# A change to a kernel

A Trainium2 kernel in raw Bass. Each change is traced through the code before it is run; then its result is given, and at the end why.

## The inputs

From the reference program:

~~~python
kernel_name = 'mk_hybrid_d2_jaxref_r8_c460b9'
~~~

The reference program's inputs, by name, type and shape:

~~~text
L0_attn_a_x: float32 [1, 2048, 256]
L0_attn_a_Wq: float32 [256, 256]
L0_attn_a_Wk: float32 [256, 256]
L0_attn_a_Wv: float32 [256, 256]
L0_attn_a_Wo: float32 [256, 256]
L0_attn_b_Wq: float32 [256, 256]
L0_attn_b_Wk: float32 [256, 256]
L0_attn_b_Wv: float32 [256, 256]
L0_attn_b_Wo: float32 [256, 256]
L0_ffn_w_gate: float32 [1024, 256]
L0_ffn_w_up: float32 [1024, 256]
L0_ffn_w_down: float32 [256, 1024]
L1_attn_a_W_attn: float32 [256, 768]
L1_attn_a_W_proj: float32 [256, 256]
L1_attn_a_lambda_q1: float32 [256]
L1_attn_a_lambda_k1: float32 [256]
L1_attn_a_lambda_q2: float32 [256]
L1_attn_a_lambda_k2: float32 [256]
L1_attn_b_Wkv: float32 [256, 64]
L1_attn_b_Wkup: float32 [64, 256]
L1_attn_b_Wvup: float32 [64, 256]
L1_attn_b_Wq: float32 [256, 256]
L1_attn_b_Wqr: float32 [256, 64]
L1_attn_b_Wkr: float32 [64, 64]
L1_attn_b_Wo: float32 [256, 256]
L1_ffn_weight: float32 [256, 256]
L1_ffn_scale: float32 [256]
~~~

## The kernel

This version passes the check below. Parts that the changes do not touch are left out, as marked.

~~~python
from contextlib import ExitStack
import numpy as np
import concourse.bass as bass
from concourse import mybir
F32 = mybir.dt.float32
F32R = mybir.dt.float32r
BF16 = mybir.dt.bfloat16
I32 = mybir.dt.int32
ALU = mybir.AluOpType
ACT = mybir.ActivationFunctionType
AX = mybir.AxisListType
P = 128
T, D, HID = 2048, 256, 1024
H, DH = 16, 16
NB = T // P
CH = 512
NC = T // CH
BPC = CH // P
KD = D // P
# ... lines 20 to 25 stand in the diff
ROPE = 64
LATENT = 64
LN_EPS = 1e-5
EPS = 1e-7
LOWEST = -3.0e38
# ... lines 31 to 33 left out
LAG = 2
SETS = 3
# ... lines 36 to 42 stand in the diff
    def next(self):
        self.k += 1
        return self.base + self.k
# ... lines 46 to 73 stand in the diff
        self.max_rows_in = s("max_rows_in")
        self.rope_in = s("rope_in")
        self.slot_ready = s("slot_ready")
        self.slot_free = s("slot_free")
        self.neg_ready = s("neg_ready")
        self.rows_high = s("rows_high")
        self.shift_exp = s("shift_exp")
        self.rest_ready = s("rest_ready")
        self.rest_used = s("rest_used")
        self.score_ready = s("score_ready")
        self.exp_done = s("exp_done")
        self.mask_done = s("mask_done")
# ... lines 86 to 163 stand in the diff
    ctx = ExitStack()
    with ctx:
        def sb(name, shape, dt=F32):
            return ctx.enter_context(nc.sbuf_tensor(name, shape, dt))
        def sem(name):
            return ctx.enter_context(nc.semaphore(name))
        def sb_at(name, shape, dt, offset):
            return nc.alloc_sbuf_tensor_at(name, shape, dt, offset=offset)
        def next_offset():
            return (nc.sbuf_base + 31) // 32 * 32
# ... lines 174 to 181 stand in the diff
        k_at = next_offset()
        KR = sb("KR", [P, 2 * NP * T], F32R)
        KF = sb_at("KF", [P, 2 * NP * T], F32, k_at)
        PF = sb("PF", [P, SETS * HG * CH])
        PT = PF[:].rearrange("p (u j t) -> p u j t", u=SETS, j=HG)
        wa_at = next_offset()
        WA = sb("WA", [P, 6144])
        RQ = sb_at("RQ", [P, 2, T], F32R, wa_at)
        wb_at = next_offset()
        WB = sb("WB", [P, 4096])
        RK = sb_at("RK", [P, 2, T], F32R, wb_at)
        WC = sb("WC", [P, 3072])
        MASK = sb("MASK", [P, CH], BF16)
        JUNK = sb("JUNK", [P, BPC * D], BF16)
        OS = sb("OS", [P, CH])
        IDF = sb("IDF", [P, P])
# ... lines 198 to 204 left out
        MX = sb("MX", [P, NC, 2 * NP * BPC])
        MRH = sb("MRH", [2 * NP * BPC, P], F32R)
        MRL = sb("MRL", [2 * NP * BPC, P], F32R)
        EM = sb("EM", [P, 2, BPC, HG])
# ... lines 209 to 217 left out
        PS = ctx.enter_context(nc.psum_tensor("PS", [P, 8 * CH], F32))
        bank = lambda b, n=CH, o=0: PS[:, b * CH + o:b * CH + o + n]
# ... lines 220 to 230 left out
        FS = PF[:, 0:(NB - 1) * D].rearrange("p (b d) -> p b d", d=D)
        TRI = PF[:, (NB - 1) * D:(NB - 1) * D + P]
        ONES = PF[:, (NB - 1) * D + P:NB * D]
        VREST = [WC[:, BPC * D * c:BPC * D * (c + 1)].rearrange("p (b d) -> p b d", d=D) for c in range(NC - 1)]
# ... lines 235 to 261 left out
        L0 = Layer("a", True, True, False, sem)
        L1 = Layer("b", False, False, False, sem)
        L2 = Layer("c", True, False, True, sem)
# ... lines 265 to 276 left out
        const_ready = sem("const_ready")
        gp = sem("gp")
        d_ready, d_free = sem("d_ready"), sem("d_free")
        a_ready, a_free = sem("a_ready"), sem("a_free")
# ... lines 281 to 286 left out
        fs_ready = sem("fs_ready")
# ... lines 288 to 298 left out
        ar_in = [sem(f"ar_in{i}") for i in range(AR_RING)]
# ... lines 300 to 311 left out
        PROJ = {"p0": (L0, W0, T ** -0.5), "p1": (L1, W1A, None), "p2": (L2, W2, (DH + ROPE) ** -0.5)}
# ... lines 313 to 316 left out
        D_COUNT, A_COUNT, HT_AT = {}, {}, []
        NORM_OF = {}
        d_total, a_total = 0, 0
        for kind, steps in PROGRAM:
# ... lines 321 to 339 left out
        ar_place, ar_use = [], []
        for n, (tb, _, _, _) in enumerate(L2.tiles):
# ... lines 342 to 348 stand in the diff
        ROPE_DMAS = 16 * 8
        PARTS_ORDER = [("q", 0), ("q", 1), ("k", 0), ("k", 1)]
        N_CONST = 9
        ROPE_PARTS = ((0, 0), (0, 1), (1, 0))
        passed = {n: sem(f"passed_{n}") for n in ("sp", "pool", "dve")}
        def settled(name, engine):
            engine.sem_inc(passed[name], 1)
        @block.sync
        def _(sp):
# ... lines 358 to 396 left out
            def load_stacks(L, group, parity, t=slice(0, T), pieces=range(3)):
                for n in pieces:
                    for dst, w, i in ((QR, "q", (0, 0, 1)[n]), (KR, "k", (0, 1, 0)[n])):
                        x = scr[L.name, w][i, bass.ds(group * (HG * DH), HG * DH), t].rearrange("(q h d) t -> h d q t", q=NP, h=2)
                        for h in range(2):
                            rows = slice(HALF * h + n * DH, HALF * h + (n + 1) * DH)
                            y = dst[rows, bass.ds(parity * (NP * T), NP * T)].bitcast(F32)
                            sp.dma_start(y.rearrange("d (q t) -> d q t", q=NP)[:, :, t], x[h]).then_inc(L.stack_in, 16)
# ... lines 405 to 411 left out
            def max_rows(L, parity, c, ring):
                sp.wait_ge(L.slot_free, ring)
                settled("sp", sp)
                for i, src in enumerate((MRH, MRL)):
                    for x in range(2 * NP):
                        h, q = x // NP, x % NP
                        row = HALF * h + SROWS + i
                        dst = QR[row:row + 1, bass.ds(parity * (NP * T) + (q * T + c * CH), CH)].bitcast(F32)
# ... lines 420 to 440 stand in the diff
                t = slice(c * CH, (c + 1) * CH)
                for n in pieces:
                    dst, w, i = ((RQ, "q", 0), (RK, "k", 0), (RQ, "q", 1), (RK, "k", 1))[n]
                    for h in range(2):
                        sp.dma_start(dst[HALF * h:HALF * (h + 1), i, t].bitcast(F32), scr_r[w][i, :, t]).then_inc(L.rope_in, 16)
# ... lines 446 to 454 left out
            def attention(L):
                if not L.rope:
                    parts_in_dram(L, NC - 1)
                load_chunk(L, NC - 1)
                if L.name == "b":
                    sp.wait_ge(d_free, D_COUNT["B"])
                    sp.dma_start(W1A["o"], km(a["proj"])).then_inc(wo1_in, 16)
                if L.rope:
                    half = NP * T
                    sp.dma_start(KR[SROWS:KROWS, half:2 * half].bitcast(F32), KR[SROWS:KROWS, 0:half].bitcast(F32)).then_inc(L.ones_in, 16)
                    for i in range(NC):
                        sp.wait_ge(ar_out[i], 16 * ar_place.count(i))
                    for n in range(AR_RING):
# ... lines 468 to 488 stand in the diff
                            sp.dma_start(dst, src).then_inc(w2_in, 16)
                        half = ROPE // 2
                        for i in range(2):
                            for h in range(2):
                                o = half * (h if i == 0 else 1 - h)
                                dst = slice(o, o + half)
                                src = slice(half * h, half * (h + 1))
                                sp.dma_start(WQR[i][:, :, dst], km(a["qr"])[:, :, src]).then_inc(w2_in, 16)
                                sp.dma_start(WKR[i][:, dst], a["kr"][:, src]).then_inc(w2_in, 16)
                    continue
                for k, c, d0, a0 in steps:
                    if (k, c) == ("p1", 0):
# ... lines 501 to 507 stand in the diff
                        project(k, c, d0)
                    if k == "ar":
# ... lines 510 to 516 left out
        def _(pool):
# ... lines 518 to 523 left out
            def constant(ins):
                ins.then_inc(const_ready, 1)
                pool.wait_ge(const_ready, consts.next())
# ... lines 527 to 532 left out
            for rows in (slice(0, HALF), slice(HALF, P)):
# ... lines 534 to 537 left out
                link(g_.memset(MKP[rows], 0.0))
                ins = g_.affine_select(out=MKP[rows], in_=MKP[rows], compare_op=ALU.is_ge, fill=LOWEST, base=0,
# ... lines 540 to 546 stand in the diff
            constant(g_.affine_select(out=ZLAST[:], in_=ZLAST[:], compare_op=ALU.is_ge, fill=LOWEST, base=P - 2,
                                      pattern=[[0, 1]], channel_multiplier=-1))
            link(g_.memset(KR[HALF // 2:HALF, :].bitcast(F32), 1.0))
            constant(g_.memset(KR[HALF + HALF // 2:P, :].bitcast(F32), 1.0))
            def suffixes():
                pool.wait_ge(a_free, rest_a0)
                link(g_.memset(TRI, 1.0))
# ... lines 554 to 591 stand in the diff
                    if L.zeros:
# ... lines 593 to 601 stand in the diff
                        pool.wait_ge(w1_in, 16)
                        half = D // 2
                        for n, w in enumerate(("q", "k")):
                            for i in range(2):
                                dst = W1A[w].rearrange("p k (h i d) -> p k h i d", i=2, d=DH // 2)[:, :, :, i, :]
# ... lines 607 to 611 left out
        def _(pe):
# ... lines 613 to 741 left out
            def rest_products():
                for n in range(NB // 2):
                    x = a_bank()
                    for i in range(2):
                        b = 2 * n + i
                        dst = bank(x, D, i * D)
# ... lines 748 to 759 stand in the diff
                        pe.wait_ge(L.slot_free, slots[h][1])
                    ins = mm(bank(slots[h][0], w), QR[rows, t0 + tb * P:t0 + (tb + 1) * P], KR[rows, t0 + s0:t0 + s0 + w],
                             start=True, stop=not masked)
                    if not masked:
                        ins.then_inc(L.slot_ready, 1)
                if masked:
                    for r in range(2):
                        for h in range(2):
                            rows = slice(HALF * h, HALF * (h + 1))
# ... lines 769 to 777 stand in the diff
                            n = ring.next()
# ... lines 779 to 816 stand in the diff
                            ins = mm(dst[h], KR[rows, t0 + sb_ * P:t0 + (sb_ + 1) * P], QR[rows, t0 + c * CH + off:t0 + (c + 1) * CH],
                                     start=True, stop=not L.rope)
                            if not L.rope:
                                ins.then_inc(L.score_ready, 1)
                        if L.rope:
                            for r in range(len(ROPE_PARTS)):
                                for h in range(2):
                                    ins = rope_product(dst[h], h, RK, sb_ * P, P, RQ, c * CH + off, CH - off, r, start=False)
                                    if r == len(ROPE_PARTS) - 1:
# ... lines 826 to 857 stand in the diff
            norm_of = {}
            for kind, steps in PROGRAM:
# ... lines 860 to 877 left out
        def _(act):
# ... lines 879 to 881 left out
            def take(dst, src_of, scale=1.0, rows=P):
                n = na.next() - 1
                act.wait_ge(a_ready, n + 1)
                src = src_of(4 + n % 4)
                if scale == 1.0:
                    return sc.copy(dst, src)
                return sc.mul(dst, src, scale)
# ... lines 889 to 897 left out
            def main(k, c, d0, a0):
# ... lines 899 to 917 left out
                if k in ("p0", "p1", "p2"):
                    L, W, scale = PROJ[k]
                    for i, (w, e) in enumerate(PARTS_ORDER):
# ... lines 921 to 927 left out
                        sc.activation(STG[:, n % 2, 0, :].bitcast(F32R), bank((d0 + i) % 4), ACT.Copy, scale=factor).then_inc(high_ready, 1)
                    if L.rope:
                        for _ in "qk":
                            n = parts.next() - 1
# ... lines 932 to 940 stand in the diff
                        act.wait_ge(d_ready, d0 + 2 * m + 1)
                        if n > 2:
                            act.wait_ge(d_free, gates[n - 3])
                        gates.append(d0 + 2 * m + 1)
                        sc.activation(TH[:, n % 2, :], bank((d0 + 2 * m) % 4), ACT.Tanh, scale=0.5).then_inc(tanh_ready, 1)
# ... lines 946 to 949 left out
            def norm_copies(c):
                for k in range(KD):
                    take(HT[:, c, k, :], bank).then_inc(a_free, 1)
            gates = []
            for kind, steps in PROGRAM:
# ... lines 955 to 984 stand in the diff
                    main(k, c, d0, a0)
# ... lines 986 to 989 left out
        def _(dve):
# ... lines 991 to 1036 left out
            def main(k, c, d0, a0):
# ... lines 1038 to 1107 left out
                if k in ("hyp", "hypout"):
# ... lines 1109 to 1135 left out
                    if k == "hypout":
                        done[-1].then_inc(x_done, 1)
# ... lines 1138 to 1159 stand in the diff
                            src = bank((n - 1) % SLOTS, w)
                            y = x + h * NP * BPC
                            if L.rope:
                                if n > 2:
                                    dve.wait_ge(L.slot_free, n - 2)
                                ins = v.tensor_tensor_reduce(out=JUNK[:, h * CH:h * CH + w], in0=src, in1=AR[a % AR_RING][:, 0:w],
                                                             scale=1.0, scalar=LOWEST, op0=ALU.add, op1=ALU.max,
                                                             accum_out=MP[:, i, c, y:y + 1])
                            else:
# ... lines 1169 to 1182 stand in the diff
                        v.tensor_scalar(MRH[:], src, -1.0, None, ALU.mult).then_inc(L.rows_high, 1)
                        dve.wait_ge(L.rows_high, count + 1)
# ... lines 1185 to 1192 stand in the diff
                        dst = ON[:, b0:b0 + BPC, f:f + HG * DH].rearrange("p b (j d) -> p b j d", d=DH)
                        if L.zeros:
                            dve.wait_ge(L.rest_ready, 4 + 2 * (cell + 1))
                            dve.wait_ge(L.rest_used, 2 + cell)
                            v.tensor_tensor(RZ[:], src[:, :, :, DH], TZ[:, c % 2], ALU.add).then_inc(L.out_read, 1)
# ... lines 1198 to 1220 left out
            def attention(L):
                link(v.memset(MP[:], LOWEST))
                if L.zeros:
                    link(v.memset(MP[:, NC], 0.0))
                    link(v.tensor_copy(MP[:, NC, NC - 1, BPC - 1::BPC], ZLAST[:].to_broadcast([P, 2 * NP])))
                if L.rope:
# ... lines 1227 to 1238 stand in the diff
                        dve.wait_ge(const_ready, N_CONST)
                        lambdas()
# ... lines 1241 to 1250 left out
_NAMES = {"x": "L0_attn_a_x", "L0a_q": "L0_attn_a_Wq", "L0a_k": "L0_attn_a_Wk", "L0a_v": "L0_attn_a_Wv", "L0a_o": "L0_attn_a_Wo",
# ... lines 1252 to 1261 left out
    first = (np.arange(P) % DH < DH // 2).astype(np.float32)
# ... lines 1263 to 1267 left out
    given = {k: np.ascontiguousarray(inputs[n]) for k, n in _NAMES.items()}
# ... lines 1269 to 1274 left out
~~~

## The check

Each version is built for the chip and then run in the instruction-level simulator with its race detector on. The run must end, and the outputs must be finite and agree with the reference within bounds. A version can fail by a data race, a semaphore race, a deadlock, NaN or inf, wrong values, a read of memory that it has not written, or a refusal by the build. The simulator fills memory that was never written with NaN and refuses most reads of bytes that still belong to an earlier tile.

## Change 1, to the kernel above

~~~diff
--- before.py
+++ after.py
@@ -20,6 +20,7 @@
 HG = 4
 NG = H // HG
 NP = HG // 2
+VW = DH + 1
 HALF = 64
 SROWS = 3 * DH
 KROWS = SROWS + 2
@@ -36,7 +37,8 @@
 PAIRS = 2
 SLOTS = 3
 AR_RING = 5
-MARGIN = 0.04
+STACK_STEP = 5
+SLACK = 9.0
 class Count:
     def __init__(self, base=0):
         self.base, self.k = base, 0
@@ -46,28 +48,26 @@
 class Layer:
     def __init__(self, name, causal, zeros, rope, sem):
         self.name, self.causal, self.zeros, self.rope = name, causal, zeros, rope
-        self.units = []
-        self.chunk_last = []
-        for c in range(NC):
-            for sb in range(BPC * (c + 1) if causal else NB):
-                self.units.append((c, sb, max(0, sb - BPC * c) * P if causal else 0))
-            self.chunk_last.append(len(self.units) - 1)
-        self.chunk_first = [0] + [u + 1 for u in self.chunk_last[:-1]]
+        self.units, self.chunk_first, self.chunk_last = [], [], []
+        for g in range(NG):
+            for c in range(NC):
+                self.chunk_first.append(len(self.units))
+                for sb in range(BPC * (c + 1) if causal else NB):
+                    self.units.append((g, c, sb, max(0, sb - BPC * c) * P if causal else 0))
+                self.chunk_last.append(len(self.units) - 1)
+        self.n_unit = len(self.units)
+        self.n_group = self.n_unit // NG
         self.jobs = []
-        for tb in range(NB):
-            end = (tb + 1) * P if causal else T
-            for i, s0 in enumerate(range(0, end, CH)):
-                w = min(CH, end - s0)
-                self.jobs += [(p, tb, i, s0, w, causal and s0 + w == end) for p in range(NP)]
-        self.tiles = [(tb, i, s0, w) for p, tb, i, s0, w, _ in self.jobs if p == 0] if rope else []
-        self.n_unit = len(self.units)
-        self.n_exp = NP * self.n_unit
+        for g in range(NG):
+            for tb in range(NB):
+                end = (tb + 1) * P if causal else T
+                for i, s0 in enumerate(range(0, end, CH)):
+                    w = min(CH, end - s0)
+                    self.jobs += [(g, p, tb, i, s0, w, causal and s0 + w == end) for p in range(NP)]
+        self.tiles = [(tb, i, s0, w) for g, p, tb, i, s0, w, _ in self.jobs if p == 0 and g == 0] if rope else []
         self.masked = [u for u in range(self.n_unit) if self.diagonal(u)]
         self.mask_no = {u: NP * n for n, u in enumerate(self.masked)}
-        self.n_mask = NP * len(self.masked)
         self.plan()
-        ring = lambda steps: sum(TAKES[s[0]] for s in steps if s[0] in TAKES)
-        self.r_first, self.r_stage = ring(self.first), ring(self.stage)
         s = lambda x: sem(f"{name}_{x}")
         self.stack_in = s("stack_in")
         self.ones_in = s("ones_in")
@@ -86,78 +86,73 @@
         self.pv_done = s("pv_done")
         self.out_saved = s("out_saved")
         self.out_read = s("out_read")
-        self.v_ready = s("v_ready")
         self.chain = s("chain")
     def diagonal(self, u):
-        c, sb, off = self.units[u]
+        _, c, sb, off = self.units[u]
         return self.causal and sb >= BPC * c
     def plan(self):
-        width = lambda u: (CH - self.units[u][2]) / CH
-        ones, chunk_end = [], {}
-        for n, (p, tb, i, s0, w, diag) in enumerate(self.jobs):
-            ones.append(((1.2 if self.rope else 1.07) * w / CH + (0.34 if self.rope else 0.1), ("max", n)))
-            if n + 1 == len(self.jobs) or self.jobs[n + 1][1] // BPC > tb // BPC:
-                c = tb // BPC
-                ones += [(0.35, ("neg", c)), (0.8, ("mtr", c))]
-                chunk_end[c] = sum(x[0] for x in ones)
-        total = sum(x[0] for x in ones)
-        twos = []
+        width = lambda u: (CH - self.units[u][3]) / CH
+        ones, done_at = [], []
+        for n, (g, p, tb, i, s0, w, diag) in enumerate(self.jobs):
+            ones.append(((1.24 if self.rope else 1.14) * w / CH + (0.34 if self.rope else 0.1), ("max", n)))
+            if n + 1 == len(self.jobs) or self.jobs[n + 1][2] // BPC != tb // BPC:
+                cell = g * NC + tb // BPC
+                ones += [(0.35, ("neg", cell)), (0.8, ("mtr", cell))]
+                done_at.append(sum(x[0] for x in ones))
+        total = done_at[-1]
+        twos, starts = [], []
+        run = 0.0
+        def two(cost, *step):
+            nonlocal run
+            twos.append((cost, step))
+            run += cost
         for u in range(self.n_unit + LAG):
+            if u in self.chunk_first:
+                starts.append(run)
             if u < self.n_unit:
-                twos += [((0.9 if self.rope else 0.25) * width(u) + 0.1, ("score", u, p)) for p in range(NP)]
+                for p in range(NP):
+                    two((0.9 if self.rope else 0.3) * width(u) + 0.1, "score", u, p)
             if u >= LAG:
-                k = u - LAG
-                at = len(twos)
-                twos.insert(at, (1.05 * width(k) + 0.2, ("pv", k)))
-        whole = sum(x[0] for x in twos)
-        start, run = {}, 0.0
+                two(1.05 * width(u - LAG) + 0.2, "pv", u - LAG)
+        whole = run
+        points = [(x, min(total, y + SLACK)) for x, y in zip(starts, done_at)] + [(whole, total)]
+        hull = []
+        for pt in points:
+            while len(hull) > 1 and (hull[-1][1] - hull[-2][1]) * (pt[0] - hull[-2][0]) <= (pt[1] - hull[-2][1]) * (hull[-1][0] - hull[-2][0]):
+                hull.pop()
+            hull.append(pt)
+        def target(x):
+            for (x0, y0), (x1, y1) in zip(hull, hull[1:]):
+                if x <= x1:
+                    return y0 + (y1 - y0) * (x - x0) / (x1 - x0)
+            return total
+        steps, late, run, given, at = [], [], 0.0, 0.0, 0
         for cost, step in twos:
+            while at < len(ones) and given < target(run + cost / 2):
+                given += ones[at][0]
+                steps.append(ones[at][1])
+                at += 1
             if step[0] == "score" and step[1] in self.chunk_first and step[2] == 0:
-                start[self.chunk_first.index(step[1])] = run / whole
+                cell = self.chunk_first.index(step[1])
+                while ("mtr", cell) in [x for _, x in ones[at:at + 200]]:
+                    given += ones[at][0]
+                    steps.append(ones[at][1])
+                    at += 1
+                if self.zeros:
+                    if cell == 0:
+                        steps.append(("rest",))
+                    steps.append(("shift", cell))
+            if late and late[0][0] <= run:
+                steps.append(late.pop(0)[1])
+            steps.append(step)
             run += cost
-        lead = max(chunk_end[c] - start[c] * total for c in range(NC)) + MARGIN * total
-        n_lead, run = 0, 0.0
-        while run < lead:
-            run += ones[n_lead][0]
-            n_lead += 1
-        while ones[n_lead][1][0] == "mtr":
-            n_lead += 1
-        self.first = [s + (0,) for _, s in ones[:n_lead]]
-        if self.zeros:
-            self.first.insert(n_lead // 2, ("rest",))
-        def merge(ahead):
-            steps, late, run, given, at = [], [], 0.0, 0.0, 0
-            work = total + NC * OTR_WORK
-            for cost, step in twos:
-                while at < len(ahead) and given < (run + cost / 2) / whole * work:
-                    given += ahead[at][0]
-                    steps.append(ahead[at][1])
-                    at += 1
-                if step[0] == "score" and step[1] in self.chunk_first and step[2] == 0:
-                    c = self.chunk_first.index(step[1])
-                    need = ("mtr", c, 0)
-                    while need in [s for _, s in ahead[at:]]:
-                        given += ahead[at][0]
-                        steps.append(ahead[at][1])
-                        at += 1
-                    if self.zeros:
-                        steps.append(("shift", c))
-                if late and late[0][0] <= run:
-                    steps.append(late.pop(0)[1])
-                    given += OTR_WORK
-                steps.append(step)
-                run += cost
-                if step[0] == "pv" and step[1] in self.chunk_last:
-                    assert not late
-                    c = self.chunk_last.index(step[1])
-                    steps.append(("save", c))
-                    late.append((run + 3.0, ("otr", c)))
-            steps += [s for _, s in ahead[at:]]
-            return steps + [s for _, s in late]
-        rest = [(x, s + (0,)) for x, s in ones[n_lead:]]
-        self.stage = merge(rest + [(x, s + (1,)) for x, s in ones[:n_lead]])
-        self.last = merge(rest)
-OTR_WORK = 0.8
+            if step[0] == "pv" and step[1] in self.chunk_last:
+                assert not late
+                cell = self.chunk_last.index(step[1])
+                steps.append(("save", cell))
+                late.append((run + 3.0, ("otr", cell)))
+        steps += [x for _, x in ones[at:]]
+        self.steps = steps + [x for _, x in late]
 TAKES = {"max": 2, "mtr": 1, "otr": 1}
 def build(nc, a, out):
     nc.disable_value_cache = True
@@ -174,8 +169,10 @@
         X = sb("X", [P, NB, D])
         HT = sb("HT", [P, NC, KD, CH])
         ON = HT[:].rearrange("p c k t -> p (c k t)").rearrange("p (b d) -> p b d", d=D)
-        VALL = sb("VALL", [P, NB, D])
-        VG = sb("VG", [P, NB, HG, 2 * DH])
+        VO = sb("VO", [P, NB * H * VW + 2 * DH - VW])
+        VALL = VO[:, 0:NB * H * VW].rearrange("p (b h d) -> p b h d", h=H, d=VW)
+        VALUES = VALL[:, :, :, 0:DH]
+        v_tile = lambda b, h: VO[:, (b * H + h) * VW:(b * H + h) * VW + 2 * DH]
         q_at = next_offset()
         QR = sb("QR", [P, 2 * NP * T], F32R)
         QF = sb_at("QF", [P, 2 * NP * T], F32, q_at)
@@ -342,7 +339,6 @@
             ar_place.append(n % NC)
             ar_use.append(ar_place.count(ar_place[n]))
         L_KEY = {"a": "A", "b": "B", "c": "C"}
-        AR_LOADS = [sum(n % AR_RING == r for n in range(len(L2.tiles))) for r in range(AR_RING)]
         block = ctx.enter_context(nc.Block())
         STACK_DMAS = 16 * 12
         ROW_DMAS = 16 * 8
@@ -420,21 +416,34 @@
                         sp.dma_start(dst.rearrange("o (b t) -> o b t", t=P), src[x * BPC:(x + 1) * BPC, :].bitcast(F32))\
                             .then_inc(L.max_rows_in, 16)
             def ar_load(L, n):
-                tb, i, s0, w = L.tiles[n]
+                tb, i, s0, w = L.tiles[n % len(L.tiles)]
                 sp.dma_start(AR[n % AR_RING][:, 0:w], scr_ar[tb, :, s0:s0 + w]).then_inc(ar_in[n % AR_RING], 16)
-            def rows_of(L, steps, group, base, more=True):
+            def attention_steps(L):
                 ring = 0
-                for step in steps:
+                n_tiles = NG * len(L.tiles)
+                stacks = {}
+                for g in range(2, NG):
+                    for i in range(3):
+                        stacks[(g - 1) * L.n_group - 1 + STACK_STEP * i] = (g, i)
+                for step in L.steps:
                     if step[0] in TAKES:
                         ring += TAKES[step[0]]
                     if step[0] == "mtr":
-                        max_rows(L, (group + step[2]) & 1, step[1], base + ring)
-                    if L.rope and step[0] == "max" and L.jobs[step[1]][0] == NP - 1:
+                        g, c = divmod(step[1], NC)
+                        max_rows(L, g & 1, c, ring)
+                    if L.rope and step[0] == "max" and L.jobs[step[1]][1] == NP - 1:
                         n = step[1] // NP + AR_RING
-                        if more or n < len(L.tiles):
-                            sp.wait_ge(L.slot_free, base + ring)
+                        if n < n_tiles:
+                            sp.wait_ge(L.slot_free, ring)
                             settled("sp", sp)
-                            ar_load(L, n % len(L.tiles))
+                            ar_load(L, n)
+                    if step[0] == "pv" and step[1] in stacks:
+                        g, i = stacks[step[1]]
+                        if i == 0:
+                            sp.wait_ge(L.pv_done, (g - 1) * L.n_group)
+                            sp.wait_ge(L.stack_in, (g - 1 + NC) * STACK_DMAS)
+                            settled("sp", sp)
+                        load_stacks(L, g, g & 1, pieces=range(i, i + 1))
             def load_rope(L, c, pieces=range(4)):
                 if c > 0 and pieces[0] == 0:
                     sp.wait_ge(L.rope_in, c * ROPE_DMAS)
@@ -468,21 +477,12 @@
                         ar_load(L, n)
                 sp.wait_ge(L.stack_in, NC * STACK_DMAS)
                 load_stacks(L, 1, 1)
-                rows_of(L, L.first, 0, 0)
-                with sp.Fori(0, NG - 2) as g:
-                    rows_of(L, L.stage, g, g * L.r_stage + L.r_first)
-                    sp.wait_ge(L.pv_done, (g + 1) * L.n_unit)
-                    sp.wait_ge(L.stack_in, (g + (NC + 1)) * STACK_DMAS)
-                    settled("sp", sp)
-                    load_stacks(L, g + 2, g & 1)
-                g = NG - 2
-                rows_of(L, L.stage, g, g * L.r_stage + L.r_first)
-                rows_of(L, L.last, g + 1, (g + 1) * L.r_stage + L.r_first, more=False)
+                attention_steps(L)
             for kind, steps in PROGRAM:
                 if steps is None:
                     attention(att[kind])
                     if kind == "A":
-                        sp.wait_ge(L0.pv_done, NG * L0.n_unit)
+                        sp.wait_ge(L0.pv_done, L0.n_unit)
                         for dst, src in ((W2["q"], km(a["L1b_q"])), (W2["o"], km(a["L1b_o"])), (WN, km(a["hyp_w"])),
                                          (SCALE, a["hyp_scale"].partition_broadcast(P)),
                                          (WKV, km(a["kv"])), (WKUP, a["kup"]), (WVUP, a["vup"])):
@@ -501,7 +501,7 @@
                         sp.wait_ge(l1w_free, 1)
                         sp.dma_start(WAT, km(a["attn"])).then_inc(w1_in, 16)
                     if (k, c) == ("p2", 0):
-                        sp.wait_ge(L1.pv_done, NG * L1.n_unit)
+                        sp.wait_ge(L1.pv_done, L1.n_unit)
                         sp.dma_start(COS, a["cos"]).then_inc(rope_tab_in, 16)
                         sp.dma_start(SIN, a["sin"]).then_inc(rope_tab_in, 16)
                     if k in PROJ:
@@ -540,7 +540,7 @@
                                        pattern=[[HALF, 2], [-1, P]], channel_multiplier=1)
                 link(ins) if rows.start == 0 else constant(ins)
             constant(g_.memset(ONE[:], 1.0))
-            constant(g_.memset(VG[:, :, :, DH:2 * DH], 1.0))
+            constant(g_.memset(VO[:], 1.0))
             link(g_.iota(CNTI[:], [[-P, NB]], base=T - 1, channel_multiplier=-1))
             constant(g_.tensor_copy(CNT[:], CNTI[:]))
             link(g_.memset(ZLAST[:], 0.0))
@@ -554,38 +554,32 @@
                 link(g_.affine_select(out=TRI, in_=TRI, compare_op=ALU.is_gt, fill=0.0, base=0,
                                       pattern=[[-1, P]], channel_multiplier=1))
                 link(g_.memset(ONES, 1.0))
-                g_.tensor_copy(FS[:, NB - 2], VALL[:, NB - 1]).then_inc(fs_ready, 1)
+                sums = FS.rearrange("p b (h d) -> p b h d", d=DH)
+                g_.tensor_copy(sums[:, NB - 2], VALUES[:, NB - 1]).then_inc(fs_ready, 1)
                 for n, b in enumerate(range(NB - 3, -1, -1)):
                     pool.wait_ge(fs_ready, n + 1)
-                    g_.tensor_tensor(FS[:, b], FS[:, b + 1], VALL[:, b + 1], ALU.add).then_inc(fs_ready, 1)
-            def stage(L, g):
-                quarter = NB // 4
-                for i in range(4):
-                    b = slice(quarter * i, quarter * (i + 1))
-                    src = VALL[:, b, bass.ds(g * (HG * DH), HG * DH)].rearrange("p b (j d) -> p b j d", d=DH)
-                    g_.tensor_copy(VG[:, b, :, 0:DH], src).then_inc(L.v_ready, 1)
-                for step in L.stage:
+                    g_.tensor_tensor(sums[:, b], sums[:, b + 1], VALUES[:, b + 1], ALU.add).then_inc(fs_ready, 1)
+            def attention_steps(L):
+                for step in L.steps:
                     if step[0] == "shift":
-                        c = step[1]
-                        pool.wait_ge(L.shift_exp, g * NC + (c + 1))
-                        pool.wait_ge(L.rest_used, g * NC + (c + 1))
+                        cell = step[1]
+                        g, c = divmod(cell, NC)
+                        pool.wait_ge(L.shift_exp, cell + 1)
+                        pool.wait_ge(L.rest_used, cell + 1)
                         settled("pool", pool)
-                        rest = VREST[c][:, :, bass.ds(g * (HG * DH), HG * DH)].rearrange("p b (j d) -> p b j d", d=DH)
+                        rest = VREST[c][:, :, g * HG * DH:(g + 1) * HG * DH].rearrange("p b (j d) -> p b j d", d=DH)
                         g_.tensor_tensor(TV[:, c % 2], rest, EM[:, c % 2].unsqueeze(3).to_broadcast([P, BPC, HG, DH]), ALU.mult)\
                             .then_inc(L.rest_ready, 1)
                         count = CNT[:, BPC * c:BPC * (c + 1)].unsqueeze(2).to_broadcast([P, BPC, HG])
                         g_.tensor_tensor(TZ[:, c % 2], EM[:, c % 2], count, ALU.mult).then_inc(L.rest_ready, 1)
-                    if step[0] != "score":
-                        continue
-                    _, u, q = step
-                    c, sb_, off = L.units[u]
-                    if L.diagonal(u):
+                    if step[0] == "score" and L.diagonal(step[1]):
+                        _, u, q = step
+                        off = L.units[u][3]
                         tile = PT[:, u % SETS, 2 * q:2 * q + 2, off:off + P]
-                        pool.wait_ge(L.exp_done, g * L.n_exp + (NP * u + q + 1))
+                        pool.wait_ge(L.exp_done, NP * u + q + 1)
                         settled("pool", pool)
                         g_.affine_select(out=tile, in_=tile, compare_op=ALU.is_ge, fill=0.0, base=0,
                                          pattern=[[0, 2], [1, P]], channel_multiplier=-1).then_inc(L.mask_done, 1)
-                pool.wait_ge(L.pv_done, (g + 1) * L.n_unit)
             for kind, steps in PROGRAM:
                 if steps is None:
                     L = att[kind]
@@ -593,9 +587,7 @@
                         suffixes()
                         pool.sem_inc(L.rest_used, 2)
                         pool.sem_inc(L.rest_ready, 4)
-                    pool.wait_ge(a_free, A_COUNT[kind])
-                    with pool.Fori(0, NG) as g:
-                        stage(L, g)
+                    attention_steps(L)
                     continue
                 for k, c, d0, a0 in steps:
                     if (k, c) == ("p1", 0):
@@ -748,12 +740,12 @@
                         if b < NB - 1:
                             pe.wait_ge(fs_ready, NB - 1 - b)
                             mm(dst, ONES, FS[:, b], start=True, stop=False)
-                        ins = mm(dst, TRI, VALL[:, b], start=b == NB - 1, stop=True)
+                        ins = mm(dst, TRI, VALUES[:, b], start=b == NB - 1, stop=True)
                     ins.then_inc(a_ready, 1)
-            def max_pair(L, n, slots, off):
-                p, tb, i, s0, w, diag = L.jobs[n]
+            def max_pair(L, n, slots):
+                g, p, tb, i, s0, w, diag = L.jobs[n]
                 masked = diag and not L.rope
-                t0 = off + p * T
+                t0 = (g % 2 * NP + p) * T
                 for h in range(2):
                     rows = slice(HALF * h, HALF * h + SROWS)
                     if slots[h][1]:
@@ -769,9 +761,12 @@
                             ins = mm(bank(slots[h][0], P, w - P), IDP[rows, r, :], MKP[rows, r, :], start=False, stop=r == 1)
                             if r == 1:
                                 ins.then_inc(L.slot_ready, 1)
-            def attention_steps(L, steps, group, base):
-                ring = Count(base)
-                for step in steps:
+            def attention(L):
+                pe.wait_ge(d_free, D_COUNT[L_KEY[L.name]])
+                pe.wait_ge(a_free, rest_a0 if L.zeros else A_COUNT[L_KEY[L.name]])
+                pe.wait_ge(const_ready, N_CONST)
+                ring = Count()
+                for step in L.steps:
                     if step[0] in TAKES:
                         slots = []
                         for _ in range(TAKES[step[0]]):
@@ -779,38 +774,38 @@
                             slots.append(((n - 1) % SLOTS, n - SLOTS if n > SLOTS else None))
                         slot = slots[0][0]
                         if step[0] != "max" and slots[0][1]:
-                            pe.wait_ge(L.slot_free, n - SLOTS)
+                            pe.wait_ge(L.slot_free, slots[0][1])
                     if step[0] == "rest":
                         rest_products()
                     if step[0] == "max":
-                        _, job, nxt = step
-                        tb = L.jobs[job][1]
-                        if group + nxt > 0 and job == 0:
-                            pe.wait_ge(L.stack_in, (NC + group + nxt) * STACK_DMAS)
-                        if group + nxt == 0 and tb % BPC == 0 and (job == 0 or L.jobs[job - 1][1] != tb):
+                        job = step[1]
+                        g, _, tb, i = L.jobs[job][:4]
+                        if g > 0 and tb == 0 and i == 0 and L.jobs[job][1] == 0:
+                            pe.wait_ge(L.stack_in, (NC + g) * STACK_DMAS)
+                        if g == 0 and tb % BPC == 0 and i == 0 and L.jobs[job][1] == 0:
                             pe.wait_ge(L.stack_in, (tb // BPC + 1 if L.causal else NC) * STACK_DMAS)
-                        max_pair(L, job, slots, (group + nxt) % 2 * NP * T)
+                        max_pair(L, job, slots)
                     if step[0] == "mtr":
-                        pe.wait_ge(L.neg_ready, (group + step[2]) * NC + step[1] + 1)
-                        nc.tensor.transpose(bank(slot, P)[0:2 * NP * BPC], MX[:, step[1], :], IDF[:]).then_inc(L.slot_ready, 1)
+                        pe.wait_ge(L.neg_ready, step[1] + 1)
+                        nc.tensor.transpose(bank(slot, P)[0:2 * NP * BPC], MX[:, step[1] % NC, :], IDF[:]).then_inc(L.slot_ready, 1)
                     if step[0] == "otr":
-                        pe.wait_ge(L.out_saved, group * NC + (step[1] + 1))
+                        pe.wait_ge(L.out_saved, step[1] + 1)
                         for i in range(BPC):
                             ins = nc.tensor.transpose(bank(slot, P, i * P), OS[:, i * P:(i + 1) * P], IDF[:])
                         ins.then_inc(L.slot_ready, 1)
                     if step[0] == "score":
                         _, u, q = step
-                        c, sb_, off = L.units[u]
-                        t0 = group % 2 * NP * T + q * T
+                        g, c, sb_, off = L.units[u]
+                        t0 = (g % 2 * NP + q) * T
                         if u in L.chunk_first and q == 0:
-                            pe.wait_ge(L.max_rows_in, (group * NC + c + 1) * ROW_DMAS)
-                        if L.zeros and (group, u, q) == (0, 0, 0):
+                            pe.wait_ge(L.max_rows_in, (g * NC + c + 1) * ROW_DMAS)
+                        if L.zeros and (u, q) == (0, 0):
                             pe.wait_ge(a_free, A_COUNT["A"])
-                        if L.rope and group == 1 and u == 0 and q == 0:
+                        if L.rope and (u, q) == (L.n_group, 0):
                             pe.wait_ge(L.ones_in, 16)
                         n = NP * u + q
                         if n >= PAIRS:
-                            pe.wait_ge(L.exp_done, group * L.n_exp + (n - PAIRS + 1))
+                            pe.wait_ge(L.exp_done, n - PAIRS + 1)
                         dst = [bank(SLOTS + 2 * (n % PAIRS) + h, CH - off) for h in range(2)]
                         for h in range(2):
                             rows = slice(HALF * h, HALF * h + KROWS)
@@ -826,32 +821,19 @@
                                         ins.then_inc(L.score_ready, 1)
                     if step[0] == "pv":
                         u = step[1]
-                        c, sb_, off = L.units[u]
+                        g, c, sb_, off = L.units[u]
                         first, last = u in L.chunk_first, u in L.chunk_last
-                        if first and c == 0:
-                            pe.wait_ge(L.v_ready, group * 4 + 1)
-                        if sb_ % 4 == 0 and c == (sb_ // 4 if L.causal else 0):
-                            pe.wait_ge(L.v_ready, group * 4 + (sb_ // 4 + 1))
-                        if first and group * NC + c > 0:
-                            pe.wait_ge(L.out_saved, group * NC + c)
+                        if first and u > 0:
+                            pe.wait_ge(L.out_saved, g * NC + c)
                         if L.diagonal(u):
-                            pe.wait_ge(L.mask_done, group * L.n_mask + (L.mask_no[u] + NP))
+                            pe.wait_ge(L.mask_done, L.mask_no[u] + NP)
                         else:
-                            pe.wait_ge(L.exp_done, group * L.n_exp + NP * (u + 1))
+                            pe.wait_ge(L.exp_done, NP * (u + 1))
                         for j in range(HG):
-                            ins = mm(PS[32 * j:32 * j + 2 * DH, 7 * CH + off:8 * CH], VG[:, sb_, j, :], PT[:, u % SETS, j, off:CH],
+                            ins = mm(PS[32 * j:32 * j + 2 * DH, 7 * CH + off:8 * CH], v_tile(sb_, HG * g + j), PT[:, u % SETS, j, off:CH],
                                      start=first, stop=last, tile_position=(0, 32 * j), skip_group_check=True)
                         ins.then_inc(L.pv_done, 1)
-            def attention(L):
-                pe.wait_ge(d_free, D_COUNT[L_KEY[L.name]])
-                pe.wait_ge(a_free, rest_a0 if L.zeros else A_COUNT[L_KEY[L.name]])
-                pe.wait_ge(const_ready, N_CONST)
-                attention_steps(L, L.first, 0, 0)
-                for g in range(NG - 1):
-                    attention_steps(L, L.stage, g, g * L.r_stage + L.r_first)
-                g = NG - 1
-                attention_steps(L, L.last, g, g * L.r_stage + L.r_first)
-                pe.wait_ge(L.slot_free, NG * L.r_stage)
+                pe.wait_ge(L.slot_free, ring.k)
                 pe.wait_ge(L.out_saved, NG * NC)
             pe.wait_ge(const_ready, 1)
             norms = Count()
@@ -932,9 +914,12 @@
                             act.wait_ge(parts_out[n % 2], 16 * (n // 2))
                             act.wait_ge(rope_ready, rope_parts.next())
                             sc.copy(STG[0:ROPE, n % 2, 0, :].bitcast(F32R), TH[0:ROPE, n % 2, :]).then_inc(high_ready, 1)
+                    if (k, c) == ("p0", 0):
+                        act.wait_ge(const_ready, N_CONST)
                     for h in range(2):
                         b0 = BPC * c + 2 * h
-                        take(VALL[:, b0:b0 + 2, :], lambda b: bank(b).rearrange("p (b d) -> p b d", d=D)).then_inc(a_free, 1)
+                        take(VALUES[:, b0:b0 + 2].rearrange("p b h d -> p (b h) d"),
+                             lambda b: bank(b).rearrange("p (x d) -> p x d", d=DH)).then_inc(a_free, 1)
                 if k == "ffn":
                     for m in range(HID // P):
                         n = c_tanh.next()
@@ -955,30 +940,30 @@
                 if steps is None:
                     L = att[kind]
                     act.sem_inc(L.out_read, 1)
-                    with act.Fori(0, NG) as g:
-                        for step in L.stage:
-                            if step[0] == "shift":
-                                c = step[1]
-                                act.wait_ge(L.neg_ready, g * NC + (c + 1))
-                                act.wait_ge(L.rest_ready, g * (2 * NC) + (2 * c + 2))
-                                shift = EM[:, c % 2].rearrange("p b (q h) -> p h q b", h=2)
-                                sc.activation(shift, MX[:, c, :].rearrange("p (h q b) -> p h q b", h=2, q=NP), ACT.Exp, scale=-1.0)\
-                                    .then_inc(L.shift_exp, 1)
-                            if step[0] == "score":
-                                _, u, q = step
-                                off = L.units[u][2]
-                                n = NP * u + q
-                                act.wait_ge(L.score_ready, g * (2 * L.n_exp) + 2 * (n + 1))
-                                if q == 0 and u >= SETS:
-                                    act.wait_ge(L.pv_done, g * L.n_unit + (u - SETS + 1))
-                                b = SLOTS + 2 * (n % PAIRS)
-                                src = PS[:, b * CH:(b + 2) * CH].rearrange("p (h t) -> p h t", h=2)[:, :, 0:CH - off]
-                                sc.activation(PT[:, u % SETS, 2 * q:2 * q + 2, off:CH], src, ACT.Exp).then_inc(L.exp_done, 1)
-                            if step[0] == "save":
-                                c = step[1]
-                                act.wait_ge(L.pv_done, g * L.n_unit + (L.chunk_last[c] + 1))
-                                act.wait_ge(L.out_read, g * NC + (c + 1))
-                                sc.copy(OS[:], bank(7)).then_inc(L.out_saved, 1)
+                    for step in L.steps:
+                        if step[0] == "shift":
+                            cell = step[1]
+                            c = cell % NC
+                            act.wait_ge(L.neg_ready, cell + 1)
+                            act.wait_ge(L.rest_ready, 2 * cell + 2)
+                            shift = EM[:, c % 2].rearrange("p b (q h) -> p h q b", h=2)
+                            sc.activation(shift, MX[:, c, :].rearrange("p (h q b) -> p h q b", h=2, q=NP), ACT.Exp, scale=-1.0)\
+                                .then_inc(L.shift_exp, 1)
+                        if step[0] == "score":
+                            _, u, q = step
+                            off = L.units[u][3]
+                            n = NP * u + q
+                            act.wait_ge(L.score_ready, 2 * (n + 1))
+                            if q == 0 and u >= SETS:
+                                act.wait_ge(L.pv_done, u - SETS + 1)
+                            b = SLOTS + 2 * (n % PAIRS)
+                            src = PS[:, b * CH:(b + 2) * CH].rearrange("p (h t) -> p h t", h=2)[:, :, 0:CH - off]
+                            sc.activation(PT[:, u % SETS, 2 * q:2 * q + 2, off:CH], src, ACT.Exp).then_inc(L.exp_done, 1)
+                        if step[0] == "save":
+                            cell = step[1]
+                            act.wait_ge(L.pv_done, L.chunk_last[cell] + 1)
+                            act.wait_ge(L.out_read, cell + 1)
+                            sc.copy(OS[:], bank(7)).then_inc(L.out_saved, 1)
                     continue
                 pending = None
                 for k, c, d0, a0 in steps:
@@ -1138,22 +1123,22 @@
                         dve.wait_ge(x_done, c + 1)
                     else:
                         link(*done)
-            def attention_steps(L, steps, group, base, chain):
-                ring = Count(base)
+            def attention_steps(L):
+                ring, chain = Count(), Count()
                 def clink(ins):
                     ins.then_inc(L.chain, 1)
                     dve.wait_ge(L.chain, chain.next())
-                for step in steps:
+                for step in L.steps:
                     if step[0] in ("mtr", "otr"):
                         n = ring.next()
                         slot = (n - 1) % SLOTS
                         dve.wait_ge(L.slot_ready, n)
                     if step[0] == "max":
-                        p, tb, i, s0, w, diag = L.jobs[step[1]]
+                        g, p, tb, i, s0, w, diag = L.jobs[step[1]]
                         c, x = tb // BPC, p * BPC + tb % BPC
                         a = step[1] // NP
                         if L.rope and p == 0:
-                            dve.wait_ge(ar_in[a % AR_RING], 16 * ((group + step[2]) * AR_LOADS[a % AR_RING] + a // AR_RING + 1))
+                            dve.wait_ge(ar_in[a % AR_RING], 16 * (a // AR_RING + 1))
                         for h in range(2):
                             n = ring.next()
                             dve.wait_ge(L.slot_ready, n)
@@ -1169,14 +1154,14 @@
                                 ins = v.reduce_max(MP[:, i, c, y:y + 1], src, AX.X)
                             ins.then_inc(L.slot_free, 1)
                     if step[0] == "neg":
-                        c = step[1]
-                        dve.wait_ge(L.slot_free, base + ring.k)
-                        cell = (group + step[2]) * NC + c
+                        cell = step[1]
+                        c = cell % NC
+                        dve.wait_ge(L.slot_free, ring.k)
                         if L.zeros and cell >= NC:
                             dve.wait_ge(L.shift_exp, cell - NC + 1)
                         v.reduce_max(MX[:, c, :], MP[:, :, c].rearrange("p i x -> p x i"), AX.X).then_inc(L.neg_ready, 1)
                     if step[0] == "mtr":
-                        count = (group + step[2]) * NC + step[1]
+                        count = step[1]
                         if count > 0:
                             dve.wait_ge(L.max_rows_in, count * ROW_DMAS)
                         src = bank(slot, P)[0:2 * NP * BPC]
@@ -1185,8 +1170,8 @@
                         v.scalar_tensor_tensor(out=MRL[:], in0=src, scalar=-1.0, in1=MRH[:].bitcast(F32), op0=ALU.mult, op1=ALU.subtract)\
                             .then_inc(L.slot_free, 1)
                     if step[0] == "otr":
-                        c = step[1]
-                        cell = group * NC + c
+                        cell = step[1]
+                        group, c = divmod(cell, NC)
                         src = bank(slot).rearrange("p (b j d) -> p b j d", b=BPC, j=HG)
                         b0 = BPC * c
                         f = group * HG * DH
@@ -1227,12 +1212,7 @@
                     dve.wait_ge(a_free, A_COUNT[L_KEY[L.name]])
                     for i in range(NC):
                         dve.wait_ge(ar_out[i], 16 * ar_place.count(i))
-                chain = Count()
-                attention_steps(L, L.first, 0, 0, chain)
-                for g in range(NG - 1):
-                    attention_steps(L, L.stage, g, g * L.r_stage + L.r_first, chain)
-                g = NG - 1
-                attention_steps(L, L.last, g, g * L.r_stage + L.r_first, chain)
+                attention_steps(L)
             for kind, steps in PROGRAM:
                 if steps is None:
                     if kind == "A":
~~~

### Trace

1. The hunks, in order.
   - Constants: `VW = 17`, `STACK_STEP`, `SLACK`; `MARGIN` goes.
   - `Layer`: `units` and `jobs` now run over all groups, with `g` as first field.
   - `plan`: one list `steps` replaces `first`/`stage`/`last`; `rest` and `shift` are placed at cell starts, `otr` late.
   - Buffers: `VALL` and `VG` become the one tensor `VO`, with `VALUES` and `v_tile` as views. `v_ready` goes.
   - SP: `attention_steps`, with stack loads at chosen `pv` steps and a global AR ring.
   - Pool: `VO` memset, suffix sums on `VALUES`, no V copies, no final `pv_done` wait, no `a_free` wait for `A_COUNT[kind]`.
   - PE: global counts for `stack_in`, `exp_done`, `mask_done`, `out_saved`; stationary operand `v_tile`; rest products read `VALUES`.
   - ACT: waits on `const_ready` at p0, strided V writes, unrolled steps.
   - DVE: a global count on `ar_in`, global cells in `neg`, `mtr` and `otr`.

2. Space and bounds of `VO`. Its width is 16·16·17 + 32 − 17 = 4367 floats, 17468 bytes per partition, against 16384 + 8192 before, so memory shrinks. `v_tile(15, 15)` covers 255·17 = 4335 to 4367, exactly the end.

3. Does the 32-wide window feed bad rows? Columns 0–15 are head h's values, column 16 is the one, and 17–31 are the first 15 values of the next head or block. Output row 32j+16 is still the denominator, read as `src[:, :, :, DH]`. Rows 17–31 are finite leftovers that are transposed and unused. `memset(VO[:], 1.0)` fills every byte, tail included, so no NaN enters.

4. The memset against the ACT copies: the ones must not land after values. ACT now has `act.wait_ge(const_ready, N_CONST)` at p0, c 0. The number of `constant(` calls is unchanged (VG's became VO's), so 9 still holds. Later layers write only columns 0–15 of each head, so the ones survive.

5. Shapes. `VALUES[:, b0:b0+2]` merges (b h): step of b is 272 = 16·17, so it gives [P, 32, 16], and the source `(x d)` gives [P, 32, 16]. The suffix sums view FS as [P, 15, 16, 16], matching `VALUES[:, b]`. One mixed case is `mm(dst, TRI, VALUES[:, b])`: destination [P, 256], moving operand [P, 16, 16]. Both hold 256 elements in the same order. The helper `mm` is left out and the Trainium skill does not say whether shapes must match beyond the count; this is a residual risk of refusal. Offsets of 68 bytes are multiples of 4, which the Trainium skill's SBUF page requires of fp32.

6. Is V complete before pv? With `v_ready` gone, layers b and c wait `a_free` for `A_COUNT` at PE's attention start, and layer a at score (0,0). Every pv follows. For the overwrite: ACT's p1 copies wait `a_ready`, raised by PE matmuls after the whole attention, including `pe.wait_ge(L.out_saved, NG * NC)`. The Trainium skill's tensor page says matmuls complete in program order. Closed.

7. Pool's removed waits. `VREST` is read in `shift` after `shift_exp`, raised by ACT after its earlier rest copies (`a_free` is raised in the printed ACT copies, and ScalarE's queue is FIFO). The dropped last `pv_done` lets Pool go early into p1, where it waits `w1_in` and writes `W1A`. The placement of `W1A` is left out; PE's attention reads QR, KR, PT, VO and, in layer c, RQ/RK, none shown as `W1A`.

8. Stack loads. For g = 2, `stacks` holds pv n_group−1, +5 and +10. SP waits `pv_done` ≥ n_group, so group 0, same parity, is finished; then `stack_in` ≥ (1+4)·192, so group 1 is in. PE waits (4+2)·192 before group 2's first max. Each load adds 12 DMAs, 192. Counts agree and loads cannot mix.

9. Can PE reach group 2's first max before SP has passed pv n_group+9? In layer c SP waits `slot_free` at each tile, so that order would lock. Layer c costs: ones per cell 10.1, 22.7, 35.4, 48, group 116; twos 8.7, 21.7, 34.7, 47.7, group 113. The hull keeps decreasing slopes, hence lies above the points. Its group 0 peak is (64, 125); slope 1.03 reaches 232 at x ≈ 168, which is 56 into group 1. Pv n_group+9 is placed by u = n_group+11, about 30 in. Safe.
   Layer a: ones group 90, twos 72; 180 is reached at about 107, 35 into group 1, against about 20. Layer b: the lead is one cell plus 9 of 163, so 2 groups are reached about 0.7 into group 1, against 11 of 64 units. The spacing repeats for g = 3.

10. AR ring. Tiles number 4+8+12+16 = 40 per group, 160 overall. `a = job // 2` is global; slot `a % 5` needs load number `a // 5 + 1`. SP loads tile n = a + 5 as `n % 40` after `slot_free` covers p = 1. At a = 40: slot 0, ninth load, 144. The last guard `n < n_tiles` stops at 160.

11. Layer a's rest pipeline. `shift` of cell k needs `rest_used` ≥ k+1, with 2 to start, so `otr` k−2 must finish. In a c = 0 cell, save falls 2.64 after its start, so otr is due at 5.64, while the cell ends at 5.725. At the next cell's start the code appends `shift` first, then the late `otr`: shift(4g+1) stands before otr(4g−1). Does that lock? Only Pool waits there. PE skips shift and runs otr; ACT's shift needs `rest_ready` 8g+4, met by shifts up to 4g−1; DVE's otr(4g−1) needs 4+2·4g = 8g+4, also met. Pool is then released. Save(4g) comes after, so `assert not late` holds.

12. DVE's `neg` of cell k ≥ 4 waits `shift_exp` ≥ k−3. The lead is about half a group, so shift k−4 always precedes it. MX reuse is also behind mtr's `slot_ready`. `max_rows` overwrites the row of group g−2, whose scores precede that mtr on PE.

13. `rest` now comes after the leading maxima, still before score (0,0). At x = 0 the target is 7.65 + 9, so only cell 0's neg and mtr and part of cell 1 lie ahead, and none needs ACT. PE then reaches `rest_products`, ACT drains it, and shift 0 follows.

14. Rings: `slot_free` at the end is `ring.k`; DVE's neg uses `ring.k` without a base, and both count the same steps. `exp_done`, `mask_done`, `pv_done` use global u and n; `out_saved` for pv is g·4+c. At group 1, c 0: 4. Agrees.

15. Weighing: no fault is found. The riskiest new access is PE reading `v_tile` straight from `VO`, closed by the `a_free` waits and, for reuse, by ACT's `a_ready` wait. What remains is the 3-D moving operand in `mm` and the unseen `W1A` placement. The forecast is a pass.

Verdict before the run: it passes the check (chance of passing: 77 in 100).

### Result

The version passed the check. It also gave the right result on a Trainium2 chip.

## Why change 1 passed

A near version failed with a data race:

~~~text
RaceCondition: Single-core race (core 0)
WRITE(VO) without proper synchronization with prior op WRITE(VO) which is Pool instruction #19, but this WRITE is only synchronized with Pool instructions through #7.
Prior Instruction I-1638 :  PL Memset wait:S[const_ready]>=5 out=[dt.float32@VO_set:[[4367, 128], [1, 4367]]] mode=Const constant=1065353216  update:S[const_ready]++1
Current Instruction I-18644 : ACT TensorCopy wait:S[a_ready]>=5 out=[dt.float32@VO_set:[[4367, 128], [17, 32], [1, 16]]] in=[dt.float32@PS_set+2048:[[4096, 128], [1, 512]]]  update:S[a_free]++1
~~~

From that version to this one:

~~~diff
--- before.py
+++ after.py
@@ -915,4 +915,6 @@
                             act.wait_ge(rope_ready, rope_parts.next())
                             sc.copy(STG[0:ROPE, n % 2, 0, :].bitcast(F32R), TH[0:ROPE, n % 2, :]).then_inc(high_ready, 1)
+                    if (k, c) == ("p0", 0):
+                        act.wait_ge(const_ready, N_CONST)
                     for h in range(2):
                         b0 = BPC * c + 2 * h
~~~

The exposed place is the merged tensor. In the old code the Pool memset filled columns of `VG`, and ACT's value copies went to `VALL`. Now `constant(g_.memset(VO[:], 1.0))` covers all 4367 floats of each partition, and ACT's `take(VALUES[:, b0:b0 + 2]...)` writes into them. Two engines write the same bytes, and `take` waits only on `a_ready`, which PE raises.

PE's printed start waits `const_ready` for 1 only, so `a_ready` carries no promise about the later memset. The line that gives it is `act.wait_ge(const_ready, N_CONST)` at `("p0", 0)`, with nine constants counted. Later value copies follow that wait on ACT's queue.

The near version differs by exactly these two lines. Its message names I-1638, the Pool memset of `VO`, against I-18644, ACT's copy `[17, 32], [1, 16]` that waits `a_ready>=5`. The memset is Pool instruction #19, while the copy is ordered only behind Pool through #7.

Rule, from the message and the code: two engines' writes to the same bytes need a wait chain between them. The architecture page agrees: engines run in parallel and synchronize only through semaphores. If the memset landed late, ones would replace values; that outcome on a chip is not run.

The trace in hindsight. Step 4 decided it: it set the `VO` memset against the ACT copies and closed the question on the added `const_ready` wait, the very line the near version lacks. No step's conclusion is found false, but step 7's list of what PE's attention reads is incomplete: the printed code also has PE read `MX`, `OS`, `IDF`, `IDP` and `MKP`, and `FS`, `TRI` and `ONES` in `rest_products`. Recounted: 4367·4 = 17468 bytes, 12 stack DMAs = 192, 40 tiles per group with `a` = 40 needing 144, layer c's 116 against 113 per group, and in step 11 a save at 2.64, due at 5.64, in a cell of 5.725.

Step 5 left `mm` open and step 7 the placement of `W1A`, both on left-out lines; step 7 also relied on rest copies not printed. The pass settles that the build takes the mixed-shape moving operand, and that the simulator's race detector reports nothing on `W1A`. Step 15 ranks PE's `v_tile` read above the memset order that step 4 had already closed.

To carry over. When a constant fill and another engine's data writes are moved into one tensor, look for a wait by the writing engine that covers the fill itself; a semaphore from a third engine counts only as far as that engine waited.
